# A change to a kernel

A Trainium2 kernel in raw Bass. Each change is traced through the code before it is run; then its result is given, and at the end why.

## The inputs

The reference program's inputs, by name, type and shape:

~~~text
L0_attn_X: float32 [1, 2048, 128]
L0_attn_Wq: float32 [128, 1024]
L0_attn_bq: float32 [1024]
L0_attn_Wk: float32 [128, 1024]
L0_attn_Wv: float32 [128, 1024]
L0_attn_Wproj: float32 [1024, 128]
L0_attn_bproj: float32 [128]
L0_attn_Wr: float32 [128, 160]
L0_attn_br: float32 [160]
L0_attn_b_nd: float32 [10, 128]
L0_ffn_W_router: float32 [128, 8]
L0_ffn_W_gate: float32 [8, 128, 256]
L0_ffn_b_gate: float32 [8, 256]
L0_ffn_W_up: float32 [8, 128, 256]
L0_ffn_b_up: float32 [8, 256]
L0_ffn_W_out: float32 [8, 256, 128]
L0_ffn_b_out: float32 [8, 128]
~~~

## The kernel

This version passes the check below. Parts that the changes do not touch are left out, as marked.

~~~python
from contextlib import ExitStack
import concourse.bass as bass
from concourse import mybir
ALU = mybir.AluOpType
ACT = mybir.ActivationFunctionType
F32 = mybir.dt.float32
F32R = mybir.dt.float32r
U32 = mybir.dt.uint32
I32 = mybir.dt.int32
X = mybir.AxisListType.X
PE_ONLY = [mybir.EngineType.PE]
P = 128
T, D = 2048, 128
GT = 512
NGROUP = T // GT
NBLK = GT // P
NB_ALL = T // P
E, M = 8, 256
H, DQ, NB = 16, 64, 10
NR = 4 * NB
STACK = ((0, 0, NR), (NR, 0, 64 - NR), (64, 0, NR), (64 + NR, 64 - NR, NR))
NPAIR = H // 2
NQ = 4 * NBLK
NP = 2 * NQ
NH = 4 * NQ
NQK = 16
NV = 8
V_SIDE = (0, 1, 1, 0, 0, 1, 1, 0)
LAG = 2
SCORE_BANKS = 3
HALF, WIN = 64, 192
BAND_OF = (0, 3, 1, 2)
NEG = -1.0e9
EPS = 1.0e-5
SEGS = ((0, 4, 0), (4, 12, 1), (0, 8, 1), (8, 4, 0), (12, 4, 2))
NSEG = len(SEGS)
BUF_TILES = (15, 31, 15)
NT = [2 * nb + 7 for _, nb, _ in SEGS]
T0 = [sum(NT[:r]) for r in range(NSEG)]
NTILE = sum(NT)
MAXT, MAXB = max(NT), max(nb for _, nb, _ in SEGS)
PAIRS = [(r, i, min(2, NT[r] - i)) for r in range(NSEG) for i in range(0, NT[r], 2)]
P0 = [PAIRS.index((r, 0, 2)) for r in range(NSEG)] + [len(PAIRS)]
RUN1, RUN2 = (0, P0[2]), (P0[2], P0[5])
WS = 1536
FOLD_BANK = (4, 0, 1, 2, 6, 3, 4, 0)
RT = 15
RT_SEL = 9
PX = 24
PX_IDX, PX_TE = 13, 18
X_STEP = 4
Z_STEPS = (7, 11, 15)
def stats_step(g):
    return 3 if g < NGROUP - 1 else 8
def turn_step(g):
    return stats_step(g) + (5 if g < NGROUP - 1 else 4)
def logits_step(g):
    return turn_step(g) + (2 if g < NGROUP - 1 else 1)
def place_step(g):
    return 13 if g < NGROUP - 1 else 16
def step_uses(g, s):
    extra = []
    if s == X_STEP and g + 1 < NGROUP:
        extra.append(("t", g + 1))
    if s in Z_STEPS:
        extra.append(("z", g, Z_STEPS.index(s)))
    if s == turn_step(g) and g >= 1:
        extra.append(("x", 3 + g))
    if s == logits_step(g) and g >= 1:
        extra.append(("r", 3 + g))
    if s == place_step(g) and g >= 2:
        extra.append(("p", g))
    return extra
def late(g, s):
    return s < 2 or (s >= 1 and bool(step_uses(g, s - 1)))
USES = [("p", 0), ("p", 1), ("bias",), ("t", 0)]
USES += [("e", 0, q) for q in range(4)]
for _g in range(NGROUP):
    for _s in range(NQ + LAG):
        if _s + 4 < NQ:
            USES.append(("e", _g, _s + 4))
        USES += step_uses(_g, _s)
    USES.append(("z", _g, 3))
    if _g + 1 < NGROUP:
        USES += [("e", _g + 1, q) for q in range(4)]
USES += [("x", 7), ("r", 7), ("p", 4)]
ROUNDS = [(0, 0, 4), (0, 4, 12)] + [(1, 4 * k, 4) for k in range(4)]
ROUND_OF_SEG = (0, 1, 3, 4, 5)
USE = {u: i for i, u in enumerate(USES)}
NORMS = ["x0", "x1", "x2", "x3", "t0", "t1", "t2", "x4", "t3", "x5", "x6", "x7"]
NORM = {u: i for i, u in enumerate(NORMS)}
def stacked_heads(c0, c1):
    found = [(h, max(c0 - NB * h, 0), min(c1 - NB * h, NB)) for h in range(4)]
    return [(h, n0, n1) for h, n0, n1 in found if n0 < n1]
def v_count(j):
    return V_SIDE[:j + 1].count(V_SIDE[j])
def side_of(i):
    return i % 4 // 2
def tiles_before(m):
    return T0[PAIRS[m][0]] + PAIRS[m][1] if m < len(PAIRS) else NTILE
def stored_before(m, slot):
    return len([k for k in range(m) if k % 2 == slot])
def z_count(g, b):
    return 4 * g + b + 1
def macaron(nc, x_in, wq, bq, wk, wv, wproj, bproj, wr, br, brev, wrt, wg, bg, wu, bu, wo, bo, out):
    with ExitStack() as ctx:
        def sb(name, shape, dt=F32):
            return ctx.enter_context(nc.sbuf_tensor(name, shape, dt))
        def sem(name):
            return ctx.enter_context(nc.semaphore(name))
        skew = nc.dram_tensor("skew", (4, 4 * P * WIN), F32, kind="Internal").ap()
        brow = nc.dram_tensor("brow", (2, E, 512), F32, kind="Internal").ap()
        xs = [nc.dram_tensor(f"xs{i}", (n * P, D), F32, kind="Internal").ap() for i, n in enumerate(BUF_TILES)]
        ys = [nc.dram_tensor(f"ys{i}", (n * P, D), F32, kind="Internal").ap() for i, n in enumerate(BUF_TILES)]
        bank = [ctx.enter_context(nc.psum_tensor(f"bank{i}", [P, 512], F32)) for i in range(3)]
        av_banks = ctx.enter_context(nc.psum_tensor("av_banks", [P, 2, 512], F32))
        bank += [av_banks[:, i, :] for i in range(2)]
        bank += [ctx.enter_context(nc.psum_tensor(f"bank{i}", [P, 512], F32)) for i in range(5, 8)]
# ... lines 119 to 129 left out
        bias = sb("bias", [P, 12])
        BQ, BR, NBIAS = 0, 8, 12
        x = sb("x", [P, NB_ALL, D])
        xn = sb("xn", [P, 8, D])
        xh, xth = sb("xh", [P, GT], F32R), sb("xth", [P, 2, 2 * P], F32R)
        xl, xtl = sb("xl", [P, GT], F32R), sb("xtl", [P, 2, 2 * P], F32R)
        qt, kt, vt = sb("qt", [P, NPAIR, GT]), sb("kt", [P, NPAIR, GT + P]), sb("vt", [P, NBLK + 1, H * DQ])
        rs = sb("rs", [P, 4, GT], F32R)
        es = sb("es", [P, 2, 4 * P])
        wide_all = sb("wide", [P, 4 * 4 * 2 * P])
        wide = wide_all[:, 0:4 * 4 * WIN].rearrange("p (q c) -> p q c", q=4)
        work = sb("work", [P, 6144])
        lg_s = [work[:, 256 * i:256 * i + WIN] for i in range(4)]
        ex_s = [work[:, 1024 + 2 * WIN * i:1024 + 2 * WIN * (i + 1)] for i in range(4)]
        pn_s = [work[:, 3072 + 2 * WIN * i:3072 + 2 * WIN * (i + 1)] for i in range(4)]
        pt_s = [work[:, 4608 + 2 * WIN * i:4608 + 2 * WIN * (i + 1)] for i in range(4)]
        xin = es[:, :, :].rearrange("p a b -> p (a b)").rearrange("p (s k d) -> p s k d", s=4, k=2)
        sg_s = [work[:, 256 * i:256 * i + 256] for i in range(3)]
        hd_s = [work[:, 1024 + 256 * i:1280 + 256 * i] for i in range(4)]
        ys_s = work[:, 2048:2560].rearrange("p (s k d) -> p s k d", s=2, k=2)
        yl_s = work[:, 2560:2816].rearrange("p (k d) -> p k d", k=2)
        hh_s, hl_s = rs[:, 0:2, :], rs[:, 2:4, :]
        gb = wide_all[:, 4 * 4 * WIN:].rearrange("p (b k d) -> p b k d", b=NBLK, k=2)
        iota_i, part_i = work[:, 3696:3728].bitcast(I32), work[:, 3728:3729].bitcast(I32)
        zero, mask = work[:, 3072:3568], work[:, 3568:3696]
        xt_pro = [work[:, 4096 + 512 * i:4608 + 512 * i] for i in range(4)]
        xn_pro = wide_all[:, 0:2048].rearrange("p (b d) -> p b d", d=D)
        gb2 = wide_all[:, :].rearrange("p (b k d) -> p b k d", b=NB_ALL, k=2)
        ident, ltri, ones = sb("ident", [P, P]), sb("ltri", [P, P], F32R), sb("ones", [P, NBLK], F32R)
        fold, ltri_raw = work[:, 0:P], work[:, P:2 * P]
        tri = sb("tri", [P, E, E])
        epst, mhalf, mone, gate = sb("epst", [P, NBLK]), sb("mhalf", [P, NBLK]), sb("mone", [P, NBLK]), sb("gate", [P, 4])
# ... lines 162 to 165 left out
        var_all, rstd_all, nmean_all, nmr_all = (sb(n, [P, 2, NBLK]) for n in ("var", "rstd", "nmean", "nmr"))
        ln_pro = work[:, 3760:4080].rearrange("p (n c) -> p n c", n=4)
        def norm_bufs(n):
            if n >= 4:
                i = n % 2
                return (st_all[:, i], mv_all[:, i], var_all[:, i], rstd_all[:, i], nmean_all[:, i], nmr_all[:, i])
            b = ln_pro[:, n, :]
            return (b[:, 0:24].rearrange("p (t c) -> p t c", t=NBLK), b[:, 24:32].rearrange("p (t c) -> p t c", t=NBLK),
                    b[:, 32:36], b[:, 36:40], b[:, 40:44], b[:, 44:48])
        nmx, sums, rsum = sb("nmx", [P, NH]), sb("sums", [P, NH]), sb("rsum", [P, NH])
        lg, mx, dl, ex = sb("lg", [P, NBLK, E]), sb("mx", [P, NBLK]), sb("dl", [P, NBLK, E]), sb("ex", [P, NBLK, E])
        se, s2, den, rden = (sb(n, [P, NBLK]) for n in ("se", "s2", "den", "rden"))
# ... lines 178 to 182 left out
        def route_bufs(j):
            if j != 1:
                return lg[:, :, :], dl[:, :, :], ex[:, :, :], gt, eq, rank[:, :, :], ew[:, :, :], mx[:, :], se[:, :], s2[:, :], den[:, :], rden[:, :]
            g4 = [rt_pro[:, 768 * i:768 * i + 768].rearrange("p (t a b) -> p t a b", t=12, a=E) for i in range(2)]
            small = [rt_pro[:, 1536 + 96 * i:1632 + 96 * i].rearrange("p (t e) -> p t e", t=12) for i in range(4)]
            rank_ = rt_pro[:, 768:864].rearrange("p (t e) -> p t e", t=12)
            tiny = [rt_pro[:, 1920 + 12 * i:1932 + 12 * i] for i in range(5)]
            return (small[0], small[1], small[2], g4[0], g4[1], rank_, small[3], *tiny)
        sel1, sel2 = sb("sel1", [P, 18, E], F32R), sb("sel2", [P, 19, E], F32R)
        w_r = sb("w_r", [P, NB_ALL, E])
# ... lines 193 to 200 left out
        def sel_at(f, b):
            return (sel1, b + (b >= 4)) if f == 0 else (sel2, b + (b >= 8) + (b >= 12))
        raw_gu = qt[:, :, :].rearrange("p a b -> p (a b)").rearrange("p (e a m) -> p e a m", e=E, a=2)
        raw_v = vt[:, :, :].rearrange("p a b -> p (a b)")
# ... lines 205 to 210 left out
        raw_wo = kt[:, 4:8, :].rearrange("p a b -> p (a b)")[:, 0:2048]
        negs = kt[:, 2:4, :].rearrange("p a b -> p (a b)")[:, 0:4 * WIN]
        def flat(t):
            return t.rearrange("p a b -> p (a b)")
        order = [f"gu{e}" for e in range(E)] + [f"wo{i}" for i in range(4)] + ["r", "b"] + [f"qkv{i}" for i in range(6)]
        piece = {"r": (flat(raw_r), flat(r_hi[:, :, :]), flat(r_lo[:, :, :])), "b": (raw_b, b_mix[:, :], b_mix[:, :])}
# ... lines 217 to 225 left out
        def hi_count(name):
            return order.index(name) + 1
        def lo_count(name):
            return order.index(name) + 1 - (14 if name.startswith("qkv") else 0)
        def pool_count(name):
            return order.index(name) + 1 - 14
        s_x = [sem(f"x_loaded{q}") for q in range(4)]
        s_gu = [sem(f"gu_loaded{i}") for i in range(2)]
# ... lines 234 to 269 left out
        wide_full = [sem(f"wide_full{i}") for i in range(4)]
        s_full, l_ready, p_ready, rc_ready, pn_ready, pt_full, pt_done, av_full, av_done = (
            sem(n) for n in ("scores_full", "logits_ready", "exp_ready", "recip_ready", "normed_ready",
                             "pt_full", "pt_done", "av_full", "av_done"))
        block = ctx.enter_context(nc.Block())
        @block.sync
        def _(sp):
            def fill(i):
                n = BUF_TILES[i]
                k = 8 if n > 15 else 4
                w = n * D // k
                sp.dma_start(xs[i].rearrange("(p n) d -> p (n d)", p=P).rearrange("p (k w) -> p k w", k=k),
                             zero[:, 0:w].unsqueeze(1).to_broadcast([P, k, w])).then_inc(filled[i], 16)
            def load_x(q):
                sp.dma_start(x[:, 4 * q:4 * q + 4, :],
                             x_in[GT * q:GT * q + GT, :].rearrange("(t p) d -> p t d", p=P)).then_inc(s_x[q], 16)
# ... lines 286 to 298 left out
            def store_rows(m):
                r, i, k = PAIRS[m]
                sp.wait_ge(ys_ready, m + 1)
                if m == RUN2[0]:
                    sp.wait_ge(comb, NB_ALL)
                dst = ys[SEGS[r][2]][P * i:P * (i + k), :]
                sp.dma_start(dst.rearrange("(k p) d -> p k d", p=P), ys_s[:, m % 2, 0:k, :]).then_inc(ystored[m % 2], 16)
            def load_r(k):
# ... lines 307 to 310 left out
                if k == len(STACK):
                    return
                sp.dma_start(raw_bias[BR:NBIAS, row:row + c1 - c0],
                             br.rearrange("(q c) -> q c", q=4)[:, c0:c1]).then_inc(s_bias, 16)
# ... lines 315 to 340 left out
            def store_e(g, q):
                sp.wait_ge(misc_done, USE["e", g, q] + 1)
                if g or q >= 4:
                    sp.wait_ge(wide_full[q % 4], 16 * (4 * g + q // 4))
                d = skew[q % 4]
                e = es[:, q % 2, :].rearrange("p (h j) -> p h j", h=4)
                rows_ = HALF * WIN
                first = bass.AP(d.tensor, d.offset + 1, [[WIN + 1, HALF], [rows_, 4], [1, P]])
                second = bass.AP(d.tensor, d.offset + 1 + 7 * rows_, [[WIN + 1, HALF], [-rows_, 4], [1, P]])
                sp.dma_start(first, e[0:HALF]).then_inc(skew_stored[q % 2], 16)
                sp.dma_start(second, e[HALF:P]).then_inc(skew_stored[q % 2], 16)
            def load_band(g, q):
                sp.wait_ge(skew_stored[q % 2], 32 * (8 * g + q // 2 + 1))
                if q >= 4 or g:
                    sp.wait_ge(l_ready, g * NH + 4 * (q - 4) + 4)
                else:
                    sp.wait_ge(scat[1], 32 * SEGS[1][1])
                sp.dma_start(wide[:, q % 4, :].rearrange("p (h c) -> p h c", h=4),
                             skew[q % 4].rearrange("(h p c) -> p h c", h=4, p=P)).then_inc(wide_full[q % 4], 16)
            def store_x(q):
                sp.wait_ge(comb, NB_ALL + 4 * q + 4)
                sp.dma_start(out[GT * q:GT * q + GT, :].rearrange("(t p) d -> p t d", p=P),
                             x[:, 4 * q:4 * q + 4, :]).then_inc(stored, 16)
# ... lines 364 to 416 left out
        def _(pool):
            def affine(tile, pattern, base, channel, fill, op):
                return nc.gpsimd.affine_select(out=tile, in_=tile, compare_op=op, fill=fill, base=base,
                                               pattern=pattern, channel_multiplier=channel)
            def rstd_of(name):
                n = NORM[name]
                _, mv, var, rstd, nmean, nmr = norm_bufs(n)
                pool.wait_ge(mv_ready, n + 1)
                nc.gpsimd.tensor_tensor(var, mv[:, :, 1], epst[:, :], ALU.add).then_inc(var_ready, 1)
                nc.gpsimd.tensor_tensor(nmean, mv[:, :, 0], mone[:, :], ALU.mult).then_inc(var_ready, 1)
                pool.wait_ge(var_ready, 3 * n + 2)
                nc.gpsimd.tensor_tensor(rstd, var, mhalf[:, :], ALU.pow).then_inc(var_ready, 1)
                pool.wait_ge(var_ready, 3 * n + 3)
                nc.gpsimd.tensor_tensor(nmr, nmean, rstd, ALU.mult).then_inc(nmr_ready, 1)
            def scatter(r, b, after=None, rows=(0, 1)):
                b0, nb, buf = SEGS[r]
                src = xn_pro[:, b, :] if r < 2 else xn[:, b % 8, :]
                for k in rows:
                    if after is not None:
                        pool.wait_ge(gu_full, after[0] + after[1] * (2 * (b - b0) + k))
                    nc.gpsimd.indirect_dma_start(out=xs[buf], out_offset=bass.IndirectOffsetOnAxis(ap=idx[:, k, b:b + 1], axis=0),
                                                 in_=src, in_offset=None).then_inc(scat_late if r == 2 and b >= NBLK else scat[r], 16)
            def scatter_all(r):
                b0, nb, buf = SEGS[r]
                pool.wait_ge(px_link[r], PX_IDX)
                pool.wait_ge(filled[buf], 16)
                for b in range(b0, b0 + nb):
                    scatter(r, b)
            def scatter_next(i):
                if i == 0:
                    pool.wait_ge(px_link[2], PX_IDX)
                    for q in range(4):
                        pool.wait_ge(xin_full[q], 16 * (RUN1[1] // 4))
                scatter(2, i // 2, rows=(i % 2,))
            def rows_stored(r):
                for i, s in enumerate(ystored):
                    pool.wait_ge(s, 16 * stored_before(P0[r + 1], i))
            def gather_one(r, b, k):
                dst, full = (gb[:, b % NBLK, k, :], ga_full[b % NBLK]) if r < 2 else (gb2[:, b, k, :], ga2_full[b])
                nc.gpsimd.indirect_dma_start(out=dst, out_offset=None, in_=ys[SEGS[r][2]],
                                             in_offset=bass.IndirectOffsetOnAxis(ap=idx[:, k, b:b + 1], axis=0)).then_inc(full, 16)
            def gather(r, b):
                if r < 2 and b >= NBLK:
                    pool.wait_ge(comb, b - NBLK + 1)
                for k in range(2):
                    gather_one(r, b, k)
            def add_bias(g):
                pool.wait_ge(s_wp, 32)
                pool.wait_ge(xn_ready, NORM[f"t{g}"] + 1)
                rows_ = x[:, 4 * g:4 * g + 4, :]
                nc.gpsimd.tensor_tensor(rows_, rows_, bp_s[:, :].unsqueeze(1).to_broadcast([P, NBLK, D]), ALU.add).then_inc(bias_added, 1)
            def attention(g):
                for p in range(NP):
                    if p == 2 and g + 1 < NGROUP:
                        rstd_of(f"t{g + 1}")
                    if p == 2 * stats_step(g) + 2 and g >= 1:
                        rstd_of(f"x{3 + g}")
                    if g == NGROUP - 1 and p % 2 == 0:
                        scatter_next(p // 2)
                    if p == 10 and g + 1 < NGROUP:
                        add_bias(g + 1)
                    if p == 14 and g + 1 < NGROUP:
                        pool.wait_ge(s_full, g * NQ + 4)
                        nc.gpsimd.tensor_copy(kt[:, :, 0:P], kt[:, :, GT:GT + P]).then_inc(k_carried, 1)
                    if p == 20 and g + 1 < NGROUP:
                        pool.wait_ge(av_full, g * NQ + 4)
                        nc.gpsimd.tensor_copy(vt[:, 0, :], vt[:, NBLK, :]).then_inc(v_carried, 1)
                    if p >= 4:
                        pool.wait_ge(pt_full, g * NP + p - 3)
                    pool.wait_ge(rc_ready, g * NP + p + 1)
                    ri = rsum[:, 2 * p:2 * p + 2].unsqueeze(2).to_broadcast([P, 2, WIN])
                    nc.gpsimd.tensor_tensor(pn_s[p % 4].rearrange("p (h c) -> p h c", h=2),
                                            ex_s[p % 4].rearrange("p (h c) -> p h c", h=2),
                                            ri, ALU.mult).then_inc(pn_ready, 1)
            nc.gpsimd.memset(zero, 0.0).then_inc(zeroed, 1)
# ... lines 492 to 518 left out
            def split(name):
                pool.wait_ge(split_hi, hi_count(name))
                raw, hi, lo = piece[name]
                nc.gpsimd.tensor_tensor(lo, raw, hi.bitcast(F32), ALU.subtract).then_inc(split_lo_pool, 1)
# ... lines 523 to 557 left out
            for r in (2, 3, 4):
                rows_stored(r)
                if r == 2:
                    pool.wait_ge(l_ready, NGROUP * NH)
                for b in range(SEGS[r][0], SEGS[r][0] + SEGS[r][1]):
                    for k in range(2):
                        if r < 4:
                            pool.wait_ge(gu_full, T0[r + 1] + 4 + 2 * (b - SEGS[r][0]) + k)
                        gather_one(r, b, k)
        @block.scalar
        def _(act):
            def split(name, loaded):
                act.wait_ge(*loaded)
                raw, hi, _ = piece[name]
                nc.scalar.activation(hi, raw, ACT.Copy).then_inc(split_hi, 1)
            def normalise(name):
                n = NORM[name]
                k = int(name[1:])
                _, _, _, rstd, _, nmr = norm_bufs(n)
                act.wait_ge(nmr_ready, n + 1)
                if name == "t1":
                    act.wait_ge(misc_full, USE["t", 0] + 1)
                if name == "x4":
                    act.wait_ge(misc_full, USE["t", 1] + 1)
                if name == "t3":
                    act.wait_ge(misc_full, USE["t", 2] + 1)
                if name == "x5":
                    act.wait_ge(misc_full, USE["t", 3] + 1)
                if name == "x6":
                    act.wait_ge(scat[2], 32 * NBLK)
                if name == "x7":
                    act.wait_ge(scat_late, 32 * NBLK)
                for t in range(NBLK):
                    n = P - 1
                    if name[0] == "t":
                        dst, b, n = xn[:, (0, 0, 4, 4)[k] + t, :], 4 * k + t, P
                    elif k < 4:
                        dst, b = xn_pro[:, 4 * k + t, :], 4 * k + t
                    else:
                        dst, b = xn[:, 4 * (k % 2) + t, :], 4 * (k - 4) + t
                    ins = nc.scalar.activation(dst[:, 0:n], x[:, b, 0:n], ACT.Identity, scale=rstd[:, t:t + 1], bias=nmr[:, t:t + 1])
                if name[0] == "x" and k >= 4:
                    ins = nc.scalar.activation(xn[:, 4 * (k % 2):4 * (k % 2) + 4, P - 1:P], ones[:, :].bitcast(F32).unsqueeze(2), ACT.Copy)
                ins.then_inc(xn_ready, 1)
            def x_route(k):
                if k < 4:
                    act.wait_ge(turned, k + 1)
                    nc.scalar.activation(xt_pro[k], bank[k][:, :], ACT.Copy).then_inc(xT_done, 1)
                    return
                act.wait_ge(misc_full, USE["x", k] + 1)
                act.wait_ge(rt_link, (k - 2) * RT)
                act.wait_ge(px_link[{4: 1, 5: 1, 6: 2, 7: 3}[k]], PX)
                nc.scalar.activation(ge[:, :], misc[:, :], ACT.Copy).then_inc(misc_done, 1)
            def route_exp(j):
                dl_, ex_ = route_bufs(j)[1:3]
                act.wait_ge(rt_link, j * RT + 3)
                nc.scalar.activation(ex_, dl_, ACT.Exp).then_inc(ex_ready, 1)
            def x_hi(g):
                act.wait_ge(misc_full, USE["t", g] + 1)
                nc.scalar.activation(xh[:, :], misc[:, :], ACT.Copy).then_inc(xh_ready, 1)
            def xt_hi(m):
                k = PAIRS[m][2]
                act.wait_ge(xt_full, m + 1)
                if m >= 2:
                    act.wait_ge(gu_full, tiles_before(m - 1))
                nc.scalar.activation(xth[:, m % 2, 0:P * k], bank[3][:, 0:P * k], ACT.Copy).then_inc(xth_ready, 1)
            def silu(n):
                act.wait_ge(gu_full, n + 1)
                if n >= 3:
                    act.wait_ge(hd_ready, n - 2)
                nc.scalar.activation(sg_s[n % 3], bank[n % 3][:, 0:M], ACT.Silu).then_inc(sg_ready, 1)
            def hidden_hi(m):
                k = PAIRS[m][2]
                act.wait_ge(ht_full, m + 1)
                if m >= 2:
                    act.wait_ge(y_full, m - 1)
                nc.scalar.activation(hh_s[:, m % 2, 0:256 * k], ptb[m % 2][:, 0:256 * k], ACT.Copy).then_inc(hh_ready, 1)
            def y_lo(m):
                k = PAIRS[m][2]
                act.wait_ge(y_full, m + 1)
                if m >= 1:
                    act.wait_ge(ys_ready, m)
                nc.scalar.activation(yl_s[:, 0:k, :], acc[:, 0:256 * k].rearrange("p (k c) -> p k c", k=k)[:, :, P:2 * P],
                                     ACT.Copy).then_inc(yl_ready, 1)
# ... lines 642 to 653 left out
            def e_out(g, q):
                if g or q >= 2:
                    act.wait_ge(skew_stored[q % 2], 32 * (8 * g + q // 2))
                act.wait_ge(misc_full, USE["e", g, q] + 1)
                nc.scalar.activation(es[:, q % 2, :], misc[:, :], ACT.Copy).then_inc(misc_done, 1)
            def qk_out(g, i):
                act.wait_ge(qkv_full[0], g * (NQK // 2) + i // 4 * 2 + i % 2 + 1)
                src = bank[i % 4][:, :]
                if i < 8:
                    if i == 0 and g:
                        act.wait_ge(k_carried, g)
                    nc.scalar.activation(kt[:, i, P:], src, ACT.Copy).then_inc(qkv_done[0], 1)
                else:
                    nc.scalar.activation(qt[:, i - 8, :], src, ACT.Identity, scale=0.125,
                                         bias=bias[:, BQ + i - 8:BQ + i - 7]).then_inc(qkv_done[0], 1)
            def r_out(g, q):
                act.wait_ge(rs_full, g * 4 + q + 1)
                nc.scalar.activation(rs[:, q, :], ptb[q % 2][:, :], ACT.Identity,
                                     bias=bias[:, BR + q:BR + q + 1]).then_inc(rs_hi, 1)
            def v_out(g, j):
                act.wait_ge(v_full[0], g * (NV // 2) + v_count(j))
                if j == 0 and g:
                    act.wait_ge(v_carried, g)
                c = 512 * (j % 2)
                nc.scalar.activation(vt[:, 1 + j // 2, c:c + 512], v_bank[j % 3][:, :], ACT.Copy).then_inc(v_done[0], 1)
# ... lines 679 to 687 left out
                    if g:
                        e_out(g, q)
                    if q < 2:
                        qk_out(g, 8 + q)
                qk_out(g, 12)
                qk_out(g, 13)
            def av_out(g, u):
                act.wait_ge(av_full, g * NQ + u + 1)
                nc.scalar.activation(qt[:, 2 * (u % 4):2 * (u % 4) + 2, P * (u // 4):P * (u // 4) + P],
                                     av_banks[:, :, 0:P], ACT.Copy).then_inc(av_done, 1)
            def attention(g):
                for s in range(NQ + LAG):
                    if s == 2 and g + 1 < NGROUP:
                        normalise(f"t{g + 1}")
                    if s == X_STEP + 1 and g + 1 < NGROUP:
                        x_hi(g + 1)
                    if s == stats_step(g) + 3 and g >= 1:
                        normalise(f"x{3 + g}")
                    if s == turn_step(g) + 1 and g >= 1:
                        x_route(3 + g)
                    if s < NQ:
                        if s == 0:
                            nc.scalar.activation(warm[:, :], epst[:, 0:1], ACT.Exp)
                            e_out(g, 4)
                            v_out(g, 0)
                        if s + 4 < NQ and not late(g, s):
                            e_out(g, s + 4)
                        if s > LAG:
                            av_out(g, s - LAG - 1)
                        for i in range(4):
                            if (s, i) in ((0, 2), (1, 1), (1, 3)):
                                v_out(g, 3 if s == 0 else 4 if i == 1 else 7)
                            n = 4 * s + i
                            if i % 2 == 0 and (n >= 8 or g):
                                act.wait_ge(pn_ready, g * NP + n // 2 - 3)
                            act.wait_ge(l_ready, g * NH + n + 1)
                            nc.scalar.activation(ex_s[n // 2 % 4][:, WIN * (i % 2):WIN * (i % 2) + WIN], lg_s[i],
                                                 ACT.Exp, bias=nmx[:, n:n + 1], scale=-1.0,
                                                 accum_out=sums[:, n:n + 1]).then_inc(p_ready, 1)
                            if (s == 1 and i == 1) or (s >= 2 and s + 4 < NQ and late(g, s) and i == 0):
                                e_out(g, s + 4)
                    if s == logits_step(g) + 1 and g >= 1:
                        route_exp(1 + g)
                    if s >= NQ:
                        av_out(g, s - LAG - 1)
                    if s == NQ and g + 1 < NGROUP:
                        qk_out(g + 1, 0)
                        qk_out(g + 1, 1)
                if g + 1 < NGROUP:
                    qk_out(g + 1, 4)
                av_out(g, NQ - 1)
                if g + 1 < NGROUP:
                    qk_out(g + 1, 5)
            normalise("x0")
            x_route(0)
            normalise("x1")
            normalise("x2")
            x_route(1)
            route_exp(0)
            normalise("x3")
            x_route(2)
            x_route(3)
# ... lines 750 to 761 left out
            for m in range(RUN1[0], RUN1[1] + 2):
# ... lines 763 to 769 left out
                if m == 22:
                    normalise("t0")
                if m == 23:
                    x_hi(0)
# ... lines 774 to 783 left out
            for m in range(first, RUN2[1] + 2):
                if m == first + 3:
                    normalise("x7")
                if m == first + 4:
                    x_route(7)
# ... lines 789 to 792 left out
        def _(dve):
            v = nc.vector
            def split(name):
                dve.wait_ge(split_hi, hi_count(name))
                raw, hi, lo = piece[name]
                if name == "b":
                    raw, hi, lo = raw[0:NR, :], hi[0:NR, :], lo[0:NR, :]
                v.tensor_tensor(lo, raw, hi.bitcast(F32), ALU.subtract).then_inc(split_lo, 1)
# ... lines 801 to 815 left out
            def x_lo(g):
                dve.wait_ge(xh_ready, g + 1)
                v.tensor_tensor(xl[:, :], misc[:, :], xh[:, :].bitcast(F32), ALU.subtract).then_inc(misc_done, 1)
            def route_a(j):
                f, b, nb = ROUNDS[j]
                lg_, dl_, _, _, _, _, _, mx_ = route_bufs(j)[0:8]
                if f == 0:
                    dve.wait_ge(routed, j + 1)
                    src = bank[6 + j][:, 0:nb * E]
                    v.tensor_copy(lg_, src.rearrange("p (t e) -> p t e", t=nb)).then_inc(rt_link, 1)
                else:
                    use = USE["r", j + 2]
                    dve.wait_ge(misc_full, use + 1)
                    v.tensor_copy(lg_, misc[:, 0:nb * E].rearrange("p (t e) -> p t e", t=nb)).then_inc(misc_done, 1)
                    dve.wait_ge(misc_done, use + 1)
                    v.memset(gate[:, 3:4], 0.0).then_inc(rt_link, 1)
                dve.wait_ge(rt_link, j * RT + 1)
                v.tensor_reduce(mx_, lg_, X, ALU.max).then_inc(rt_link, 1)
                dve.wait_ge(rt_link, j * RT + 2)
                v.tensor_tensor(dl_, lg_, mx_.unsqueeze(2).to_broadcast([P, nb, E]), ALU.subtract).then_inc(rt_link, 1)
# ... lines 836 to 937 left out
            def xt_lo(m):
                k = PAIRS[m][2]
                dve.wait_ge(xth_ready, m + 1)
                v.tensor_tensor(xtl[:, m % 2, 0:P * k], bank[3][:, 0:P * k], xth[:, m % 2, 0:P * k].bitcast(F32),
                                ALU.subtract).then_inc(xtl_ready, 1)
            def hidden(n):
                dve.wait_ge(sg_ready, n + 1)
                if n >= 4:
                    m = [i for i in range(len(PAIRS)) if tiles_before(i) <= n - 4 < tiles_before(i + 1)][0]
                    dve.wait_ge(ht_full, m + 1)
                v.tensor_tensor(hd_s[n % 4], bank[n % 3][:, M:2 * M], sg_s[n % 3], ALU.mult).then_inc(hd_ready, 1)
            def hidden_lo(m):
                k = PAIRS[m][2]
                dve.wait_ge(hh_ready, m + 1)
                v.tensor_tensor(hl_s[:, m % 2, 0:256 * k], ptb[m % 2][:, 0:256 * k], hh_s[:, m % 2, 0:256 * k].bitcast(F32),
                                ALU.subtract).then_inc(hl_ready, 1)
            def y_out(m):
                k = PAIRS[m][2]
                dve.wait_ge(yl_ready, m + 1)
                if m >= 2:
                    dve.wait_ge(ystored[m % 2], 16 * stored_before(m - 1, m % 2))
                v.tensor_tensor(ys_s[:, m % 2, 0:k, :], acc[:, 0:256 * k].rearrange("p (k c) -> p k c", k=k)[:, :, 0:P],
                                yl_s[:, 0:k, :], ALU.add).then_inc(ys_ready, 1)
# ... lines 961 to 972 left out
            def combine(f, b):
# ... lines 974 to 982 left out
                v.scalar_tensor_tensor(x[:, b, :], rows_[:, 1, :], wab[:, 1, b:b + 1], x[:, b, :], ALU.mult, ALU.add).then_inc(comb, 1)
            def z_add(g, b):
                dve.wait_ge(bias_added, g + 1)
                dve.wait_ge(misc_full, USE["z", g, b] + 1)
                o = x[:, 4 * g + b, :]
                v.tensor_tensor(o, misc[:, 0:P], o, ALU.add).then_inc(misc_done, 1)
                if b == 3:
                    dve.wait_ge(misc_done, USE["z", g, b] + 1)
                    v.memset(gate[:, 1:2], 0.0).then_inc(z_added, 1)
            def qk_out(g, i):
                dve.wait_ge(qkv_full[1], g * (NQK // 2) + i // 4 * 2 + i % 2 + 1)
                src = bank[i % 4][:, :]
                if i < 8:
                    if i == 2 and g:
                        dve.wait_ge(k_carried, g)
                    v.tensor_copy(kt[:, i, P:], src).then_inc(qkv_done[1], 1)
                else:
                    v.tensor_scalar(qt[:, i - 8, :], src, 0.125, bias[:, BQ + i - 8:BQ + i - 7],
                                    ALU.mult, ALU.add).then_inc(qkv_done[1], 1)
            def r_out(g, q):
                rows_ = slice(64, 64 + NR)
                dve.wait_ge(rs_hi, g * 4 + q + 1)
                v.scalar_tensor_tensor(rs[rows_, q, :], ptb[q % 2][rows_, :], bias[rows_, BR + q:BR + q + 1],
                                       rs[rows_, q, :].bitcast(F32), ALU.add, ALU.subtract).then_inc(rs_lo, 1)
            def e_masked(q):
                if q >= 2:
                    dve.wait_ge(skew_stored[q % 2], 32 * (q // 2))
                dve.wait_ge(misc_full, USE["e", 0, q] + 1)
                v.tensor_tensor(es[:, q % 2, :].rearrange("p (h j) -> p h j", h=4),
                                misc[:, :].rearrange("p (h j) -> p h j", h=4),
                                mask.unsqueeze(1).to_broadcast([P, 4, P]), ALU.add).then_inc(misc_done, 1)
            def qkv(g):
# ... lines 1015 to 1024 left out
                if g:
                    z_add(g - 1, 3)
                for q in range(4):
                    if g == 0:
# ... lines 1029 to 1036 left out
            def v_out(g, j):
                dve.wait_ge(v_full[1], g * (NV // 2) + v_count(j))
                if j == 1 and g:
                    dve.wait_ge(v_carried, g)
                c = 512 * (j % 2)
                v.tensor_copy(vt[:, 1 + j // 2, c:c + 512], v_bank[j % 3][:, :]).then_inc(v_done[1], 1)
            def pt_out(g, p):
                if p >= 4:
                    dve.wait_ge(av_full, g * NQ + p // 2 - 1)
                dve.wait_ge(pt_full, g * NP + p + 1)
                v.tensor_copy(pt_s[p % 4], ptb[p % 2][:, 0:2 * WIN]).then_inc(pt_done, 1)
            def recip(g, p):
                dve.wait_ge(p_ready, g * NH + 2 * p + 2)
                v.reciprocal(rsum[:, 2 * p:2 * p + 2], sums[:, 2 * p:2 * p + 2]).then_inc(rc_ready, 1)
            def attention(g):
                for s in range(NQ + LAG):
                    if s >= LAG:
                        pt_out(g, 2 * (s - LAG))
                    if 1 <= s <= NQ:
                        recip(g, 2 * s - 1)
                    if s >= LAG:
                        pt_out(g, 2 * (s - LAG) + 1)
                    if s == X_STEP + 1 and g + 1 < NGROUP:
                        x_lo(g + 1)
                    if s - 1 in Z_STEPS:
                        z_add(g, Z_STEPS.index(s - 1))
                    if s == logits_step(g) + 1 and g >= 1:
                        route_a(1 + g)
                    if s < NQ:
                        dve.wait_ge(s_full, g * NQ + s + 1)
                        dve.wait_ge(wide_full[s % 4], 16 * (4 * g + s // 4 + 1))
                        if s or g:
                            dve.wait_ge(p_ready, g * NH + 4 * s)
                        v.memset(gate[:, 0:1], 0.0)
                        for i in range(4):
                            n = 4 * s + i
                            v.tensor_tensor_reduce(out=lg_s[i],
                                                   in0=bank[(2 * s + i % 2) % SCORE_BANKS][:, 256 * (i // 2):256 * (i // 2) + WIN],
                                                   in1=wide[:, s % 4, WIN * BAND_OF[i]:WIN * BAND_OF[i] + WIN],
                                                   scale=-1.0, scalar=3.0e38, op0=ALU.add, op1=ALU.min,
                                                   accum_out=nmx[:, n:n + 1]).then_inc(l_ready, 1)
                        if s < 2:
                            v_out(g, (1, 5)[s])
                        recip(g, 2 * s)
                        if s < 2:
                            v_out(g, (2, 6)[s])
                        if s == 0 and g + 1 < NGROUP:
                            dve.wait_ge(comb, 4 * g + 8)
                            stats(f"t{g + 1}")
                        if s == stats_step(g) and g >= 1:
                            dve.wait_ge(z_added, g)
                            stats(f"x{3 + g}")
                    if g >= 1 and 0 < s - logits_step(g) < 4:
                        first = (4, 7, 10, RT + 1)
                        route_b(1 + g, range(first[s - logits_step(g) - 1], first[s - logits_step(g)]))
                    if s == NQ + 1 and g + 1 < NGROUP:
                        qk_out(g + 1, 2)
                    if g == 2 and 0 < s - place_step(g) < 4:
                        first = (1, 9, 17, PX + 1)
                        place(g, range(first[s - place_step(g) - 1], first[s - place_step(g)]))
                    if g == 3 and s == place_step(g) + 1:
                        place(g)
# ... lines 1099 to 1168 left out
            for m in range(first, RUN2[1] + 2):
                if m == first + 1:
                    z_add(3, 3)
                    dve.wait_ge(z_added, 4)
                    stats("x7")
# ... lines 1174 to 1192 left out
        def _(pe):
            mm = nc.tensor.matmul
            def three(out_ap, w_hi, w_lo, m_hi, m_lo):
                mm(out_ap, w_hi, m_hi, start=True, stop=False)
                mm(out_ap, w_lo, m_hi, start=False, stop=False)
                return mm(out_ap, w_hi, m_lo, start=False, stop=True)
            def claim(use):
                n = USE[use]
                if n:
                    pe.wait_ge(misc_done, n)
            def turn(src):
                for t in range(NBLK):
                    ins = nc.tensor.transpose(misc[:, P * t:P * t + P], src(t), ident[:, :])
                ins.then_inc(misc_full, 1)
            def x_turn(k):
                pe.wait_ge(xn_ready, NORM[f"x{k}"] + 1)
                if k < 4:
                    for t in range(NBLK):
                        ins = nc.tensor.transpose(bank[k][:, P * t:P * t + P], xn_pro[:, 4 * k + t, :], ident[:, :])
                    ins.then_inc(turned, 1)
                    return
                claim(("x", k))
                turn(lambda t: xn[:, 4 * (k % 2) + t, :])
            def t_turn(g):
                claim(("t", g))
                pe.wait_ge(xn_ready, NORM[f"t{g}"] + 1)
                turn(lambda t: xn[:, (0, 0, 4, 4)[g] + t, :])
            def route_first(j):
                f, b, nb = ROUNDS[j]
                pe.wait_ge(xT_done, (b + nb) // 4)
                for t in range(nb):
                    o = bank[6 + j][:, E * t:E * t + E]
                    ins = mm(o, xt_pro[(b + t) // 4][:, P * (t % 4):P * (t % 4) + P], rt_s[:, :], start=True, stop=True)
                ins.then_inc(routed, 1)
            def route(k):
                claim(("r", k))
                pe.wait_ge(misc_done, USE["x", k] + 1)
                for t in range(NBLK):
                    ins = mm(misc[:, E * t:E * t + E], ge[:, P * t:P * t + P], rt_s[:, :], start=True, stop=True)
                ins.then_inc(misc_full, 1)
# ... lines 1233 to 1243 left out
            def load_expert(m):
                r, _, k = PAIRS[m]
                if m in P0:
                    pe.wait_ge(px_link[r], PX_TE)
                for n in range(tiles_before(m), tiles_before(m) + k):
                    expert[n] = nc.values_load(te_i[0:1, n:n + 1], engines=PE_ONLY, min_val=0, max_val=(E - 1) * WS,
                                               skip_runtime_bounds_check_because="the tile's expert is held at 7 by a minimum")
            def weights(n, c, size):
                return w_flat[:, c:(E - 1) * WS + c + size][:, bass.ds(expert[n], size)]
            def xt(m):
                k = PAIRS[m][2]
# ... lines 1255 to 1259 left out
                if m == RUN2[0]:
                    pe.wait_ge(l_ready, NGROUP * NH)
                    pe.wait_ge(av_done, NGROUP * NQ)
                for i in range(k):
# ... lines 1264 to 1324 left out
            def e_mm(g, q):
                claim(("e", g, q))
                blk = slice(P * (q // 4), P * (q // 4) + P)
                mm(misc[:, :], rs[:, q % 4, blk], b_mix[:, :], start=True, stop=True).then_inc(misc_full, 1)
            def qk(g, i):
# ... lines 1330 to 1332 left out
                elif g:
                    pe.wait_ge(l_ready, g * NH)
                    if i == 3:
                        pe.wait_ge(av_done, g * NQ)
# ... lines 1337 to 1343 left out
            def r_mm(g, q):
                if q >= 2:
                    pe.wait_ge(rs_lo, g * 4 + q - 1)
                elif g:
                    pe.wait_ge(pt_done, g * NP)
                else:
                    pe.wait_ge(hl_ready, RUN1[1])
                three(ptb[q % 2][:, :], r_hi[:, q, :], r_lo[:, q, :], xh[:, :], xl[:, :]).then_inc(rs_full, 1)
            def qkv(g):
# ... lines 1353 to 1366 left out
                if g:
                    project(g - 1, 3)
                for q in range(4):
                    pe.wait_ge(rs_lo, g * 4 + q + 1)
# ... lines 1371 to 1374 left out
            def values(g, j):
                if j >= 3:
                    pe.wait_ge(v_done[V_SIDE[j - 3]], g * (NV // 2) + v_count(j - 3))
                elif j == 2:
                    if g:
                        pe.wait_ge(av_done, g * NQ)
                    else:
                        pe.wait_ge(ys_ready, RUN1[1])
                else:
                    pe.wait_ge(rs_lo, g * 4 + 4)
                t, c = P * (j // 2), 512 * (j % 2)
                three(v_bank[j % 3][:, :], xh[:, t:t + P], xl[:, t:t + P],
                      qkv_hi[:, 2, c:c + 512], qkv_lo[:, 2, c:c + 512]).then_inc(v_full[V_SIDE[j]], 1)
            def scores(g, s):
                b = s // 4
                if s >= 1:
                    pe.wait_ge(l_ready, g * NH + 4 * (s - 1) + 3)
                for jj in range(2):
                    j = 2 * (s % 4) + jj
                    for half in range(2):
                        c = P * b + HALF * half
                        for hh in range(2):
                            r, o = slice(64 * hh, 64 * hh + 64), 64 * (hh ^ half)
                            ins = mm(bank[(2 * s + half) % SCORE_BANKS][o:o + HALF, 256 * jj:256 * jj + WIN], qt[r, j, c:c + HALF],
                                     kt[r, j, c:c + WIN], start=True, stop=True)
                ins.then_inc(s_full, 1)
            def pt(g, p):
                pe.wait_ge(pn_ready, g * NP + p + 1)
                if p >= 2:
                    pe.wait_ge(pt_done, g * NP + p - 1)
                for k in range(3):
                    ins = nc.tensor.transpose(ptb[p % 2][:, P * k:P * k + P], pn_s[p % 4][:, P * k:P * k + P], ident[:, :])
                ins.then_inc(pt_full, 1)
            def av(g, u, run):
# ... lines 1409 to 1430 left out
                ins.then_inc(av_full if run == 1 else av_half, 1)
            def project(g, b):
                claim(("z", g, b))
                pe.wait_ge(av_done, g * NQ + 4 * b + 4)
                blk = slice(P * b, P * b + P)
                for j in range(NPAIR):
                    ins = mm(misc[:, 0:P], qt[:, j, blk], wp_s[:, j, :], start=(j == 0), stop=(j == NPAIR - 1))
                ins.then_inc(misc_full, 1)
            def attention(g):
                values(g, 0)
                pe.wait_ge(qkv_done[0], (g + 1) * (NQK // 2))
                pe.wait_ge(qkv_done[1], (g + 1) * (NQK // 2))
                for s in range(NQ + LAG):
                    p0, u = 2 * (s - LAG), s - LAG
                    if s >= LAG:
                        if s == LAG:
                            pe.wait_ge(v_done[V_SIDE[6]], (g + 1) * (NV // 2))
                        pt(g, p0)
                        if s == LAG:
                            pe.wait_ge(v_done[V_SIDE[7]], (g + 1) * (NV // 2))
                        pt(g, p0 + 1)
                    if s + 4 < NQ and not late(g, s):
                        e_mm(g, s + 4)
                    if u >= 1:
                        av(g, u - 1, 1)
                    if s < NQ:
                        scores(g, s)
                    elif g + 1 < NGROUP:
                        qk(g + 1, 2 * (s - NQ))
                    if s + 4 < NQ and late(g, s):
                        e_mm(g, s + 4)
                    if u >= 0:
                        av(g, u, 0)
                    if s >= NQ and g + 1 < NGROUP:
                        qk(g + 1, 1 if s == NQ else 4)
                    if s < 2:
                        for j in range(4 * s or 1, 4 * s + 4):
                            values(g, j)
                    if s == X_STEP and g + 1 < NGROUP:
                        t_turn(g + 1)
                    if s in Z_STEPS:
                        project(g, Z_STEPS.index(s))
                    if s == turn_step(g) and g >= 1:
                        x_turn(3 + g)
                    if s == logits_step(g) and g >= 1:
                        route(3 + g)
                    if s == place_step(g) and g >= 2:
                        prefix(g)
                av(g, NQ - 1, 1)
            def fold_gu(e):
                pe.wait_ge(s_gu[e // 4], 32)
                if e in (1, 2, 3, 5):
                    pe.wait_ge(xT_done, FOLD_BANK[e] + 1)
                elif e == 4:
                    pe.wait_ge(rt_link, 1)
                elif e >= 6:
                    pe.wait_ge(split_lo, lo_count(f"gu{e - 6}"))
                mm(bank[FOLD_BANK[e]][:, :], fold, flat(raw_gu[:, e]), start=True, stop=True).then_inc(folded, 1)
# ... lines 1489 to 1531 left out
            for m in range(first, RUN2[1] + 2):
                tiles(RUN2, m)
                if m == first:
                    project(3, 3)
                if m == first + 3:
                    x_turn(7)
# ... lines 1538 to 1541 left out
_INS = ["L0_attn_X", "L0_attn_Wq", "L0_attn_bq", "L0_attn_Wk", "L0_attn_Wv", "L0_attn_Wproj", "L0_attn_bproj",
        "L0_attn_Wr", "L0_attn_br", "L0_attn_b_nd", "L0_ffn_W_router", "L0_ffn_W_gate", "L0_ffn_b_gate",
        "L0_ffn_W_up", "L0_ffn_b_up", "L0_ffn_W_out", "L0_ffn_b_out"]
def kernel(**inputs):
# ... lines 1546 to 1551 left out
    for name in _INS:
# ... lines 1553 to 1559 left out
        args.append(nc.dram_tensor(f"in_{name}", a.shape, _mybir.dt.from_np(a.dtype), kind="ExternalInput").ap())
    args.append(nc.dram_tensor("out_0", (T, D), _mybir.dt.float32, kind="ExternalOutput").ap())
    macaron(nc, *args)
    r = _run(nc, [arrays], core_ids=[0])
    return r.results[0]["out_0"].reshape(1, T, D)
~~~

## The check

Each version is built for the chip and then run in the instruction-level simulator with its race detector on. The run must end, and the outputs must be finite and agree with the reference within bounds. A version can fail by a data race, a semaphore race, a deadlock, NaN or inf, wrong values, a read of memory that it has not written, or a refusal by the build. The simulator fills memory that was never written with NaN and refuses most reads of bytes that still belong to an earlier tile. The race detector takes semaphore waits and drains, with what follows from them, as order. Queue order serves between TensorE's matmuls and transposes, except in the row-tile case below; on another engine it does not order a compute instruction's write after an earlier compute instruction's read, whatever the distance. It also counts as data races, when nothing orders them, two engines on one PSUM bank and 32-partition quadrant, reads included; two matmuls from different row tiles of one tiling mode into one bank and quadrant; and two Pool instructions in which different Q7 cores both read or both write the same 16 partitions, the cores being counted from each operand's start partition. A wait on an engine's compute instruction covers its earlier compute instructions. Most reads of SBUF or PSUM bytes last written under another tensor's name are refused, padding included.

## Change 1, to the kernel above

~~~diff
--- before.py
+++ after.py
@@ -49,7 +49,7 @@
 PX = 24
 PX_IDX, PX_TE = 13, 18
 X_STEP = 4
-Z_STEPS = (7, 11, 15)
+Z_STEPS = (6, 12, 15)
 def stats_step(g):
     return 3 if g < NGROUP - 1 else 8
 def turn_step(g):
@@ -139,8 +139,8 @@
         wide_all = sb("wide", [P, 4 * 4 * 2 * P])
         wide = wide_all[:, 0:4 * 4 * WIN].rearrange("p (q c) -> p q c", q=4)
         work = sb("work", [P, 6144])
-        lg_s = [work[:, 256 * i:256 * i + WIN] for i in range(4)]
-        ex_s = [work[:, 1024 + 2 * WIN * i:1024 + 2 * WIN * (i + 1)] for i in range(4)]
+        lg_s = [work[:, WIN * i:WIN * (i + 1)] for i in range(8)]
+        ex_s = [work[:, 1536 + 2 * WIN * i:1536 + 2 * WIN * (i + 1)] for i in range(4)]
         pn_s = [work[:, 3072 + 2 * WIN * i:3072 + 2 * WIN * (i + 1)] for i in range(4)]
         pt_s = [work[:, 4608 + 2 * WIN * i:4608 + 2 * WIN * (i + 1)] for i in range(4)]
         xin = es[:, :, :].rearrange("p a b -> p (a b)").rearrange("p (s k d) -> p s k d", s=4, k=2)
@@ -570,7 +570,7 @@
                 act.wait_ge(*loaded)
                 raw, hi, _ = piece[name]
                 nc.scalar.activation(hi, raw, ACT.Copy).then_inc(split_hi, 1)
-            def normalise(name):
+            def normalise(name, blocks=range(NBLK)):
                 n = NORM[name]
                 k = int(name[1:])
                 _, _, _, rstd, _, nmr = norm_bufs(n)
@@ -587,7 +587,7 @@
                     act.wait_ge(scat[2], 32 * NBLK)
                 if name == "x7":
                     act.wait_ge(scat_late, 32 * NBLK)
-                for t in range(NBLK):
+                for t in blocks:
                     n = P - 1
                     if name[0] == "t":
                         dst, b, n = xn[:, (0, 0, 4, 4)[k] + t, :], 4 * k + t, P
@@ -596,6 +596,8 @@
                     else:
                         dst, b = xn[:, 4 * (k % 2) + t, :], 4 * (k - 4) + t
                     ins = nc.scalar.activation(dst[:, 0:n], x[:, b, 0:n], ACT.Identity, scale=rstd[:, t:t + 1], bias=nmr[:, t:t + 1])
+                if blocks[-1] != NBLK - 1:
+                    return
                 if name[0] == "x" and k >= 4:
                     ins = nc.scalar.activation(xn[:, 4 * (k % 2):4 * (k % 2) + 4, P - 1:P], ones[:, :].bitcast(F32).unsqueeze(2), ACT.Copy)
                 ins.then_inc(xn_ready, 1)
@@ -697,12 +699,8 @@
                                      av_banks[:, :, 0:P], ACT.Copy).then_inc(av_done, 1)
             def attention(g):
                 for s in range(NQ + LAG):
-                    if s == 2 and g + 1 < NGROUP:
-                        normalise(f"t{g + 1}")
                     if s == X_STEP + 1 and g + 1 < NGROUP:
                         x_hi(g + 1)
-                    if s == stats_step(g) + 3 and g >= 1:
-                        normalise(f"x{3 + g}")
                     if s == turn_step(g) + 1 and g >= 1:
                         x_route(3 + g)
                     if s < NQ:
@@ -721,11 +719,16 @@
                             if i % 2 == 0 and (n >= 8 or g):
                                 act.wait_ge(pn_ready, g * NP + n // 2 - 3)
                             act.wait_ge(l_ready, g * NH + n + 1)
-                            nc.scalar.activation(ex_s[n // 2 % 4][:, WIN * (i % 2):WIN * (i % 2) + WIN], lg_s[i],
+                            nc.scalar.activation(ex_s[n // 2 % 4][:, WIN * (i % 2):WIN * (i % 2) + WIN], lg_s[n % 8],
                                                  ACT.Exp, bias=nmx[:, n:n + 1], scale=-1.0,
                                                  accum_out=sums[:, n:n + 1]).then_inc(p_ready, 1)
                             if (s == 1 and i == 1) or (s >= 2 and s + 4 < NQ and late(g, s) and i == 0):
                                 e_out(g, s + 4)
+                    if s in (2, 3) and g + 1 < NGROUP:
+                        normalise(f"t{g + 1}", range(2 * (s - 2), 2 * (s - 1)))
+                    if s - stats_step(g) in (2, 3) and g >= 1:
+                        half = s - stats_step(g) - 2
+                        normalise(f"x{3 + g}", range(2 * half, 2 * half + 2))
                     if s == logits_step(g) + 1 and g >= 1:
                         route_exp(1 + g)
                     if s >= NQ:
@@ -1065,12 +1068,12 @@
                     if s < NQ:
                         dve.wait_ge(s_full, g * NQ + s + 1)
                         dve.wait_ge(wide_full[s % 4], 16 * (4 * g + s // 4 + 1))
-                        if s or g:
-                            dve.wait_ge(p_ready, g * NH + 4 * s)
+                        if s >= 2 or g:
+                            dve.wait_ge(p_ready, g * NH + 4 * (s - 1))
                         v.memset(gate[:, 0:1], 0.0)
                         for i in range(4):
                             n = 4 * s + i
-                            v.tensor_tensor_reduce(out=lg_s[i],
+                            v.tensor_tensor_reduce(out=lg_s[n % 8],
                                                    in0=bank[(2 * s + i % 2) % SCORE_BANKS][:, 256 * (i // 2):256 * (i // 2) + WIN],
                                                    in1=wide[:, s % 4, WIN * BAND_OF[i]:WIN * BAND_OF[i] + WIN],
                                                    scale=-1.0, scalar=3.0e38, op0=ALU.add, op1=ALU.min,
~~~

### Trace

**Step 1. Hunks, in order.**
- `Z_STEPS` goes from (7, 11, 15) to (6, 12, 15). This moves `project` on PE, `z_add` on DVE and the `("z", g, b)` entries of `USES`, and it alters `late`. It touches the `misc` bank, `misc_full` and `misc_done`.
- `lg_s` becomes eight slots of 192 columns, work[0:1536]. `ex_s` moves to work[1536:3072].
- `normalise` takes `blocks`, and returns early without an increment when the last block is not 3.
- ACT `attention`: the two `normalise` calls leave the head of the step and run as halves after the exps.
- The exp reads `lg_s[n % 8]`.
- DVE writes `lg_s[n % 8]`, and its `p_ready` wait drops by four and is skipped at g=0, s=1.

**Step 2. Space and aliases of `lg_s` and `ex_s`.** 8 x 192 = 1536, and 1536 + 4 x 384 = 3072, where `pn_s` begins, so nothing inside attention overlaps. Against the expert phase, `ex_s[1]` (1920 to 2304) now meets `ys_s` (from 2048) already at s=0, n=2. Could the store of RUN1's last rows still be reading it? The `dve.wait_ge(comb, 4 * g + 8)` in attention(0), s=0, is met by DVE's own combines. None is called inside `attention`, so combines of blocks 4 to 7 precede the first `l_ready`. The bodies of `combine` and the Pool calls around `rows_stored` are left out, so that link is only partly visible. On the way into RUN2, PE's `pe.wait_ge(av_done, NGROUP * NQ)` follows every exp and every Pool multiply, which closes `sg_s`, `hd_s`, `ys_s` and `yl_s`.

**Step 3. Is the weaker `p_ready` wait enough for eight slots?** Step s uses slots 4(s%2) to 4(s%2)+3, last read at step s-2. `g * NH + 4 * (s - 1)` covers all n below 4(s-1), which is through step s-2.
- s=2, g=0: 4, so step 0 is read.
- s=9: 32, so step 7 is read.
- s=0, g=1: 60, so step 14 of group 0 is read; s=1 gives 64, step 15.

In addition, `recip(g, 2 * s - 1)` earlier in the same DVE step waits for `p_ready` of g*NH + 4s, so the old order is still enforced for s≥1. The memsets of `gate[:, 0:1]` are ordered through `s_full`, since `scores` waits on the previous step's `l_ready`.

**Step 4. Score banks and `ex_s` reuse.** `scores(s)` reuses bank (2s+1)%3, read by i=0 and i=2 of step s-1. Its wait for `4 * (s - 1) + 3` covers both. An `ex_s` slot is rewritten after `pn_ready` g*NP + p - 3, which is Pool's reading of pair p-4. Closed.

**Step 5. The halved `normalise`.** At s=2 the blocks are 0 and 1, with no increment; at s=3 they are 2 and 3, with one `xn_ready`. The inner `n = P - 1` shadows `n` only after the waits of each call. For x names the ones column is written in the second half. In attention(1), t2 finishes at s=3 and x4 at s=6, matching `NORMS`; `t_turn` is at step 4 and `x_turn(4)` at step 8. In attention(3), x6 finishes at s=11 and `x_turn(6)` is at step 12. Pool's `add_bias` at p=10 waits on `xn_ready`, which ACT gives at s=3 needing only `pn_ready` 5. No cycle arises there, and a wait on the second half covers the first.

**Step 6. First `z` at step 6.** `project(g, 0)` waits for `av_done` g*NQ + 4. PE issues `av(g, 3, 1)` in step 6 before it, and ACT calls `av_out(g, 3)` in s=6 before its exps. The consumer, `z_add(g, 0)`, runs at DVE s=7, and step 7 is now `late`, so `e_mm(11)` comes after `scores(7)`. DVE s=7 needs `pt` 10 and 11, issued at the head of PE step 7 ahead of the claim. Progress holds, and the next claim of `misc` is met.

**Step 7. Second `z` at step 12, groups 0 to 2.** The turn, logits and place steps are 8, 10 and 13. `project(g, 1)` needs `av_done` +8, given by s=10. For g=2, `prefix` at step 13 comes after `pt(22)` and `pt(23)` of step 13, so DVE s=13 can reach `z_add`. Clean.

**Step 8. Second `z` at step 12, group 3.** `stats_step(3)` = 8, so `turn_step(3)` = 12 and `logits_step(3)` = 13. Step 12 now holds both a `z` and an `x` use, which the old 11 kept apart. `step_uses` lists z first, then x, and PE issues them in that order:
- `project(3, 1)`, raising `misc_full`;
- `x_turn(6)`, whose `claim(("x", k))` waits for `misc_done` to reach `USE["x", 6]`, which counts the z use just before it.

Who gives that increment, and when? Only `z_add(3, 1)`, called by DVE under `if s - 1 in Z_STEPS`, at s=13. Before it in DVE's s=13 stand `pt_out(g, 2 * (s - LAG))`, `recip` and `pt_out(..., +1)`, with s - LAG = 11, thus p=22 and p=23. `pt_out(3, 22)` has `dve.wait_ge(pt_full, g * NP + p + 1)`, that is 96 + 23 = 119.

PE raises `pt_full` to 119 in `pt(3, 22)`, called with p0 = 2 * (s - LAG) = 22 at s=13. PE is still at s=12, held in the claim; through step 12 it has issued p=0 to 21, so `pt_full` stands at 118.

**Step 9. Can anything open this circle?** Another increment of `misc_done` would have to stand in for z's. All earlier uses give exactly one increment of `misc_done`, and the later x6 consumer, `x_route(6)`, waits for `misc_full` of x6, which PE has not produced. Hence `misc_done` stays one short. PE waits on DVE, and DVE waits on PE's next step. The Trainium skill describes each engine as having its own instruction stream that meets the others only through semaphores, and its TensorE page lets only LDWEIGHTS move ahead while matmuls stay in program order. So `pt(22)` cannot pass the blocked transpose.

**Step 10. The old placement as a check of the count.** With z at 11, `z_add(3, 1)` ran at DVE s=12 after `pt_out` 20 and 21, both issued by PE at the head of step 12 before the claim. The circle belongs to the new value. The third z, at 15, is unchanged.

**Step 11. Forecast.** The buffers, slot waits and halves hold on the printed lines, the `ys_s` alias being the least visible. The cycle in group 3, step 12 is fixed by program order and met on every schedule. The run is expected to stop there, with PE in `claim(("x", 6))` and DVE in `pt_out(3, 22)`: a deadlock.

Verdict before the run: it deadlocks (chance of passing: 3 in 100).

### Result

The version deadlocked.

~~~text
DeadlockException: Deadlock detected!
simulate(): machine quiescent with 16 timeline(s) still parked — deadlock:
  Core 0: PE waits for ACT, ACT waits for PE.
  Core 0: PE is stuck at I-11643 (Matmult, kernel.py:1208): misc_done (Sem141) is 89 and must be >= 90. ACT I-3327 (Activation, kernel.py:612) would add 1, but comes 1 instruction after I-3326, where ACT is stuck; 8 more instructions would add to it.
  Core 0: ACT is stuck at I-3326 (EventSemaphore, just before kernel.py:612): misc_full (Sem140) is 90 and must be >= 91. PE I-11646 (Matmult, kernel.py:1208) would add 1, but comes 3 instructions after I-11643, where PE is stuck; 7 more instructions would add to it.
  Core 0: DVE is stuck at I-5888 (TensorCopy
~~~

## Trying a fix

Step 8 found it. With `USE["x", 6]` at 90, PE's `misc_done` 89 of 90 lacks `z_add(3, 1)`; ACT's `misc_full` 90 of 91 is `x_route(6)` behind that claim. DVE's line is cut. Only group 3 collides, so its second z moves to 11.

~~~diff
--- before.py
+++ after.py
@@ -51,4 +51,6 @@
 X_STEP = 4
 Z_STEPS = (6, 12, 15)
+def z_steps(g):
+    return Z_STEPS if g < NGROUP - 1 else (6, 11, 15)
 def stats_step(g):
     return 3 if g < NGROUP - 1 else 8
@@ -63,6 +65,6 @@
     if s == X_STEP and g + 1 < NGROUP:
         extra.append(("t", g + 1))
-    if s in Z_STEPS:
-        extra.append(("z", g, Z_STEPS.index(s)))
+    if s in z_steps(g):
+        extra.append(("z", g, z_steps(g).index(s)))
     if s == turn_step(g) and g >= 1:
         extra.append(("x", 3 + g))
@@ -1062,6 +1064,6 @@
                     if s == X_STEP + 1 and g + 1 < NGROUP:
                         x_lo(g + 1)
-                    if s - 1 in Z_STEPS:
-                        z_add(g, Z_STEPS.index(s - 1))
+                    if s - 1 in z_steps(g):
+                        z_add(g, z_steps(g).index(s - 1))
                     if s == logits_step(g) + 1 and g >= 1:
                         route_a(1 + g)
@@ -1472,6 +1474,6 @@
                     if s == X_STEP and g + 1 < NGROUP:
                         t_turn(g + 1)
-                    if s in Z_STEPS:
-                        project(g, Z_STEPS.index(s))
+                    if s in z_steps(g):
+                        project(g, z_steps(g).index(s))
                     if s == turn_step(g) and g >= 1:
                         x_turn(3 + g)
~~~

In group 3, `z_add(3, 1)` now runs at DVE step 12 behind `pt_out` 20 and 21, which PE feeds before it claims `misc` for x6. `project(3, 1)` at step 11 finds `av_done` from ACT step 10. Groups 0 to 2 keep step 12 and already ran through. The use list, PE and DVE share `z_steps`, so the counts agree. What remains is a race on the new buffer aliases when the second expert run starts; the printed waits seem to cover it. Chance of passing: 88 in 100.

The patched version passed the check.

The run confirms that the deadlock is gone and that the printed check finds no race in the buffer aliases that the forecast doubted; the patched version was not run on a chip. The patch cures the fault. It gives up the move to step 12 for group 3's second z. Keeping step 12 and calling `z_add(3, 1)` at DVE's step 13 before `pt_out` should also open the circle by the printed code; that was not run.

## Why change 1 failed

The rule is in the code: waits and program order must not form a circle. Before the change, the second z stood one step ahead of group 3's turn, so its consumer needed only transposes that PE issues before that claim.

The Trainium skill's page on hangs lists an unsatisfiable set of semaphore waits as a cause, so a chip would hang too (not run).

The trace in hindsight. The trace's forecast was right, and by the real cause. Steps 8 and 9 decided it, and step 10 rightly checked it against the old placement. The message's DVE line is cut, so DVE's place in `pt_out(3, 22)` rests on the printed code.

Step 5 is false in one number: "needing only `pn_ready` 5". The last wait at s=3 is at n=14, with 14 // 2 - 3 = 4, so the value is 4 past g*NP. Its conclusion still holds.

Step 2 rested partly on left-out bodies of `combine` and the Pool calls. The patched version keeps the buffers, the `p_ready` wait and the halved `normalise`, and passes, which settles those doubts for the checker only.

To carry over. When a change moves one use of a shared PSUM bank to another step, list every use of that bank per group. At each claim, check that the consumer of the use before it is not queued behind work that the producer issues only after that claim; two uses in one step are where this easily fails.
